# A change to a kernel

A Trainium2 kernel in Tile. Each change is traced through the code before it is run; then its result is given, and at the end why.

## The inputs

From the reference program:

~~~python
kernel_name = 'mk_pixart_seq_d1_seqx_r4_5fe24f'
~~~

The reference program's inputs, by name, type and shape:

~~~text
x: float32 [16, 256, 256]
cond_1024: float32 [16, 256]
ctx_1024: float32 [16, 256, 256]
L0_xcond_W_mod: float32 [256, 1536]
L0_xcond_b_mod: float32 [1536]
L0_xcond_W_qkv: float32 [256, 768]
L0_xcond_b_qkv: float32 [768]
L0_xcond_W_proj: float32 [256, 256]
L0_xcond_b_proj: float32 [256]
L0_xcond_W_qc: float32 [256, 256]
L0_xcond_b_qc: float32 [256]
L0_xcond_W_kvc: float32 [256, 512]
L0_xcond_b_kvc: float32 [512]
L0_xcond_W_cproj: float32 [256, 256]
L0_xcond_b_cproj: float32 [256]
L0_xcond_W_mlp1: float32 [256, 1024]
L0_xcond_b_mlp1: float32 [1024]
L0_xcond_W_mlp2: float32 [1024, 256]
L0_xcond_b_mlp2: float32 [256]
~~~

## The kernel

This version passes the check below. Parts that the changes do not touch are left out, as marked.

~~~python
from collections import defaultdict
from itertools import islice, zip_longest
from contextlib import ExitStack
import concourse.bass as bass
import concourse.tile as tile
from concourse import mybir
from concourse.masks import make_identity
from concourse._compat import with_exitstack
F32 = mybir.dt.float32
F32R = mybir.dt.float32r
AF = mybir.ActivationFunctionType
ALU = mybir.AluOpType
AX = mybir.AxisListType
P = 128
EPS = 1e-6
@with_exitstack
def pixart_block(
    ctx: ExitStack,
    tc: tile.TileContext,
    x, cond, ctxt,
    W_mod, b_mod, W_qkv, W_proj, b_proj, W_qc, W_kvc,
    W_cproj, b_cproj, W_mlp1, W_mlp2, b_mlp2, bias_rows,
    out,
):
    nc = tc.nc
    B, N, H = x.shape
    NH = 16
    HD = H // NH
    SCALE = HD ** -0.5
    NT = N // P
    KC = H // P
    MLP = W_mlp1.shape[1]
    NF = MLP // P
    class InOrder:
        def __init__(self, eng, on):
            self.eng, self.on = eng, on
        def __getattr__(self, op):
            f = getattr(self.eng, op)
            def issue(*a, **k):
                i = f(*a, **k)
                return tc.keep_in_program_order(i) if self.on else i
            return issue
    E_ = {'M': ((-46, -37, -26, -24, -20, -20, -18), (-24, -17, -10, -8, 1, 1, 1), (-3, 1, 4, 7, 9, 9, 9), (8, 11, 13, 15)), 'LN': {'s': 'pool', 'c': 'pool', 'q': 'pool'}, 'ON': (1, 1, 1), 'H': (7, 11, 14, 15), 'AP': 23, 'DV': (1, 2), 'E': (-14, -6, -2, 2), 'HP': (1, 0, 2), 'W1P': [(-9, 2), (-8, 2), (-7, 2), (-6, 2), (-4, 5), (-4, 7), (-3, 1), (-3, 5)], 'W2P': [(-4, 5), (-4, 7), (-3, 2), (-3, 4), (-3, 6), (-3, 7), (-2, 0), (-2, 2), (-2, 4), (-2, 6), (-1, 0)], 'PRE': 'z0qp z0kp load ld2 ld3 rest L0a L0b silu b9 brow turn b2 L0f scale hik lok T0t shift b1 T0h T0l hiq one0a loq hiv bk K0a K0m L1a L1n lov L2a L2b bq K0h K0x K0y L1e K0l K0s Q0a Q0m Q0h Q0x0 Q0y0a T1t Q0l Q0s0 Q0r ldm T1h V0a V0b z1qa T1l bv L2c z1kp L3a L3b L3p L3c K1a K1b', 'SL': {(-1, 0): 'Q1a Q1b K1x K1y K1l K1s', (-1, 1): 'T2t T2h T2p V1a Q1x Q1y Q1l Q1s', (-1, 2): 'V1b rest', (-1, 3): 'rest z2ka', (-1, 4): 'M0 rest one1 ld4', (-1, 5): 'K2a vone', (-1, 6): 'K2m z2qa', (-1, 7): 'cpm2 c1 one2', (0, 0): 'cpm0 rest', (0, 1): 'rest', (0, 4): 'rest', (1, 0): 'rest', (1, 2): 'rest', (1, 4): 'rest'}}
    PE = InOrder(nc.tensor, True)
    ACT, DVE, POOL, SP = (InOrder(e, True) for e in (nc.scalar, nc.vector, nc.gpsimd, nc.sync))
    const = ctx.enter_context(tc.tile_pool(name="const", bufs=1))
    work = ctx.enter_context(tc.tile_pool(name="work", bufs=2))
    dram = ctx.enter_context(tc.tile_pool(name="dram", bufs=2, space=bass.MemoryType.DRAM))
    psum = ctx.enter_context(tc.tile_pool(name="psum", bufs=2, space=bass.MemoryType.PSUM))
    LONG, SHORT = "gen", "tr"
    def ps_gen(name, tag=SHORT):
        return psum.tile([P, 512], F32, tag=tag, name=name, bufs=1 if tag == LONG else 3)
    zw = work.tile([P, 2, 256], F32, tag="R", name="zw", bufs=1)[:, 0]
    DVE.memset(zw, 0.0)
    wz = const.tile([P, P], F32, name="wz")
    DVE.memset(wz, 0.0)
    ident = const.tile([P, P], F32, name="ident")
    make_identity(nc, ident)
    mxs = const.tile([P, 4, 80], F32, name="mxs")
    POOL.memset(mxs, 0.0)
    mxs = [mxs[:, i] for i in range(4)]
    mhalf = const.tile([P, 2], F32, name="mhalf")
    POOL.memset(mhalf, -0.5)
    def gap(pool, n, name):
        pool.tile([P, n // 4], F32, tag=name, name=name, bufs=1)
    APART = 16
    big, qks = [], []
    for i in range(3):
        if i == 2:
            gap(const, 64, "gap_w2")
        t = const.tile([P, 16 * N + APART], F32R, name=f"big{i}")
        big.append(t[:, :16 * N].rearrange("p (s a n) -> p s a n", s=2, n=N))
        qks.append([t[:, c:c + 8 * N].rearrange("p (a n) -> p a n", n=N) for c in (0, 8 * N + APART)])
    vts = [const.tile([P, NT, NH, 32], F32, name=f"v{i}") for i in range(3)]
    wt = const.tile([P, 16 * H + 2 * APART], F32R, name="wself")
    wself = wt[:, :16 * H].rearrange("p (a h) -> p a h", h=H)
    wtok = wt[:, 8 * H + 2 * APART:].rearrange("p (a h) -> p a h", h=H)
    cb = const.tile([P, H], F32, name="cb")
    ones = cb[:8]
    DVE.memset(ones, 1.0)
    sw = work.tile([P, 2, 256], F32, tag="y", name="sw", bufs=1)
# ... lines 82 to 85 left out
    ct_ = work.tile([B, 2, H], F32, tag="qkh", name="c_sb", bufs=3)
# ... lines 87 to 89 left out
    X = {}
    def tok(ap, b):
        return ap[b].rearrange("(t p) h -> p t h", p=P)
    def load_x(b):
        X[b] = work.tile([P, NT, H], F32, tag="x", name=f"x_{b}", bufs=6)
        SP.dma_start(X[b], tok(x, b))
    brow = const.tile([32, P], F32, name="brow")
    def stage(w_ap, c0, name, tag="pt", bufs=5, t=None, q=SP):
        if t is None:
            t = work.tile([P, KC, H], F32, tag=tag, name=name, bufs=bufs)
        q.dma_start(t, w_ap[:, c0:c0 + H].rearrange("(k p) c -> p k c", p=P))
        return t
    def apart(w):
        return w.rearrange("p k (q c) -> p k c q", c=KC)
    def chunks_of(w):
        return w.rearrange("p k (c q) -> p k c q", c=KC)
    def split(hi, lo, src, eng=POOL, hp=0):
        (DVE, POOL, ACT)[E_['HP'][hp]].tensor_copy(hi, src) if E_['HP'][hp] < 2 else ACT.copy(hi, src)
        eng.tensor_tensor(lo, src, hi, ALU.subtract)
    def stage_rows(t, w_ap):
        for i in range(4):
            r = i % 2 * P + i // 2 * 64
            SP.dma_start(t[32 * i:32 * i + 32], w_ap[r:r + 64].rearrange("(g q) c -> q g c", q=32))
    def wtile(name, c):
        return [const.tile([P, KC, c], F32R, name=f"{name}{s}") for s in ("h", "l")]
# ... lines 115 to 118 left out
    cpT = const.tile([P, 12, B], F32, name="cpT")
    bqkv = const.tile([P, 6, B], F32, name="bqkv")
    sc1 = const.tile([P, 2, 2, B], F32, name="sc1")
    bT = const.tile([P, 32], F32, name="bT")
    bP = const.tile([P, 2, 2, KC], F32, name="bP")
    sT = const.tile([P, KC, B], F32, name="sT")
    gd = dram.tile([B, 4, H], F32, name="gd", bufs=1)
    cd = dram.tile([1, H], F32, name="cd", bufs=1)
    st = psum.tile([P, 2, 512], F32, tag="st", name="st", bufs=1)
    sp = psum.tile([P, 2, 512], F32, tag="s", name="s", bufs=1)
    spots = []
    def cols(dst, src, rhs, bias, name, stack=False, more=0.0):
        pst = st[:, len(spots) % 2, 2 * B * len(spots):]
        spots.append(name)
        n = 0
        for w in src:
            for t in range(w.shape[2] // P):
                for k in range(KC):
                    PE.matmul(pst[:, n * B:n * B + P], w[:, k, t::2] if stack else w[:, k, t * P:(t + 1) * P], rhs[:, k],
                              start=(k == 0), stop=(k == KC - 1))
                n += 1
        DVE.scalar_tensor_tensor(dst, pst[:, :n * B].rearrange("p (n b) -> p n b", b=B), more,
                                 bias.unsqueeze(2).to_broadcast([P, n, B]), ALU.add, ALU.add)
    def busy(n, where):
        for _ in range(n):
            PE.matmul(where[:, :P], zw[:, :P], zw[:, :P], start=True, stop=True)
    ts = [work.tile([P, 2, KC, H], F32, tag="pt", name=f"wf{i}", bufs=5) for i in range(3)]
    wm0, wm1, wk, wq, wv = (ts[i // 2][:, i % 2] for i in range(5))
    dummy = const.tile([P, 2], F32, name="dummy")
    def f_load():
        X[0] = work.tile([P, NT, H], F32, tag="x", name="x_0", bufs=6)
        ACT.dma_start(X[0], tok(x, 0))
        for i, r in enumerate((BQKV, BQC)):
            ACT.dma_start(bP[:, i], bias_rows[r:r + 4].rearrange("(s r) (q c) -> (r q) s c", r=2, c=KC))
        stage(W_mod, H, "", t=wm1)
        SP.dma_start(brow, bias_rows)
        stage(W_qkv, H, "", t=wk)
        stage(W_mod, 0, "", t=wm0)
        stage(W_qkv, 0, "", t=wq)
        load_x(1)
        stage(W_qkv, 2 * H, "", t=wv)
    def f_silu():
        ACT.activation(dummy, mhalf, AF.Tanh)
        ACT.activation(th, c_sb, AF.Tanh, scale=0.5)
        DVE.scalar_tensor_tensor(th, th, 1.0, c_sb, ALU.add, ALU.mult)
    def f_turn():
        pst = st[:, 1, 480:]
        for k in range(KC):
            PE.transpose(pst[:, k * B:(k + 1) * B], th[:, k * P:(k + 1) * P], ident[:B, :B])
        for dst in (sw[:, :, :B], sT):
            ACT.mul(dst, pst[:, :KC * B].rearrange("p (k b) -> p k b", k=KC), 0.5)
    def f_brow():
        pst = sp[:, 1, :32]
        PE.transpose(pst[:, :32], brow, ident[:32, :32])
        ACT.copy(bT, pst[:, :32])
    def f_scale():
        cols(sc1[:, 0], [wm1], sw, bT[:, BMOD + 2:BMOD + 4], "scale", more=1.0)
    def f_shift():
        cols(shT[:, :, :B], [wm0], sw, bT[:, BMOD:BMOD + 2], "shift")
    def f_b(i):
        w = (wq, wk, wv)[i]
        cols(bqkv[:, 2 * i:2 * i + 2], [w], shT, bP[:, 0, i] if i < 2 else bT[:, BQKV + 4:BQKV + 6],
             "b" + "qkv"[i], i < 2)
    def f_hi(i):
        src, dst = (wq, wk, wv)[i], (Wq, Wk, Wv)[i][0]
        if i < 2:
            src, dst = apart(src), chunks_of(dst)
        ACT.copy(dst, src)
    def f_lo(i):
        w = (Wq, Wk, Wv)[i]
        if i < 2:
            POOL.tensor_tensor(chunks_of(w[1]), apart((wq, wk)[i]), chunks_of(w[0]), ALU.subtract)
        else:
            POOL.tensor_tensor(w[1], wv, w[0], ALU.subtract)
    def f_mod_load():
        for k, w in ((0, wm0), (2, wm1)):
            stage(W_mod, (3 + k // 2) * H, "", t=w)
    def f_mod(k):
        pst = ps_gen(f"cpm{k}", SHORT)
        for n in range(KC):
            for i in range(KC):
                PE.matmul(pst[:, n * B:(n + 1) * B], (wm0, wm1)[k // 2][:, i, n * P:(n + 1) * P], sT[:, i],
                          start=(i == 0), stop=(i == KC - 1))
        DVE.tensor_tensor(cpT[:, 6 + k:8 + k], pst[:, :KC * B].rearrange("p (n b) -> p n b", b=B),
                          bT[:, BMOD + 6 + k:BMOD + 8 + k].unsqueeze(2).to_broadcast([P, KC, B]), ALU.add)
        if k:
            DVE.tensor_scalar(sc1[:, 1], cpT[:, 8:10], 1.0, None, ALU.add)
    def setup_rest():
        gb = work.tile([B, 2, 2, H], F32, tag="pt", name="gb", bufs=5)
        gA, bb = gb[:, 0], gb[:, 1]
        cs = work.tile([1, 2, H], F32, tag="xg", name="cs")
# ... lines 210 to 213 left out
        SP.dma_start(bc, b_cproj.partition_broadcast(1))
        wcp = stage(W_cproj, 0, "wcp_f", "x1", 6)
        yield
        pst = ps_gen("ps_ga")
# ... lines 218 to 243 left out
        yield
        wqc, wvc = stage(W_qc, 0, "wqc_f", "c", 2), stage(W_kvc, H, "wvc_f", "x1", 6)
        split(chunks_of(Wkc[0]), chunks_of(Wkc[1]), apart(wkc))
        yield
# ... lines 248 to 254 left out
    def layernorm(src, name):
        o = Box()
        def stats():
            o.st = work.tile([P, NT, 6], F32, tag="bnst", bufs=4, name=f"st_{name}")
            for t in range(NT):
                DVE.bn_stats(o.st[:, t], src()[:, t])
        def rstd(power=True):
            o.mv = work.tile([P, NT, 2], F32, tag="bnmv", bufs=4, name=f"mv_{name}")
            for t in range(NT):
                DVE.bn_aggr(o.mv[:, t], o.st[:, t])
            o.rs = work.tile([P, NT], F32, tag="rstd", bufs=4, name=f"rs_{name}")
            if power:
                o.pow()
        def pow():
            POOL.tensor_scalar(o.rs, o.mv[:, :, 1], EPS, None, ALU.add)
            POOL.tensor_tensor(o.rs, o.rs, mhalf, ALU.pow)
        def apply(eng=E_['LN'].get(name[0])):
            o.xn = work.tile([P, NT, H], F32, tag="xn", name=f"xn_{name}", bufs=3)
            for t in range(NT):
                if eng == "act":
                    ACT.activation(o.xn[:, t], src()[:, t], AF.Identity, bias=o.nb[:, t:t + 1],
                                   scale=o.rs[:, t:t + 1])
                else:
                    (DVE if eng == "dve" else POOL).tensor_scalar(
                        o.xn[:, t], src()[:, t], o.mv[:, t, 0:1], o.rs[:, t:t + 1],
                        ALU.subtract, ALU.mult)
        def apply_half(t, eng=POOL):
            if t == 0:
                o.xn = work.tile([P, NT, H], F32, tag="xn", name=f"xn_{name}", bufs=3)
                eng.tensor_scalar(o.xn[:, t], src()[:, t], o.mv[:, t, 0:1], o.rs[:, t:t + 1],
                                   ALU.subtract, ALU.mult)
            else:
                ACT.activation(o.xn[:, t], src()[:, t], AF.Identity, bias=o.nb[:, t:t + 1],
                               scale=o.rs[:, t:t + 1])
        def rstd_bias():
            rstd(False)
            o.nb = work.tile([P, NT], F32, tag="rstd", name=f"nb_{name}", bufs=4)
            DVE.tensor_scalar(o.nb, o.mv[:, :, 0], -1.0, None, ALU.mult)
            pow()
            POOL.tensor_tensor(o.nb, o.nb, o.rs, ALU.mult)
        o.rstd_bias = rstd_bias
        def apply_bias():
            o.nb = work.tile([P, NT], F32, tag="rstd", name=f"nb_{name}", bufs=4)
            DVE.scalar_tensor_tensor(o.nb, o.mv[:, :, 0], -1.0, o.rs, ALU.mult, ALU.mult)
        o.apply_half, o.apply_bias = apply_half, apply_bias
        def stat(t):
            if t == 0:
                o.st = work.tile([P, NT, 6], F32, tag="bnst", bufs=4, name=f"st_{name}")
            DVE.bn_stats(o.st[:, t], src()[:, t])
        o.steps, o.pow, o.stat = [stats, rstd, apply], pow, stat
        return o
    def transposed(src, name, scale=None, pool=False):
        o = Box()
        def place():
            o.ps = ps_gen(f"psT_{name}", SHORT)
        def turn(fs=range(KC)):
            if len(fs) == KC:
                place()
            for f in fs:
                for t in range(NT):
                    PE.transpose(o.ps[:, f * N + t * P:f * N + (t + 1) * P],
                                 src()[:, t, f * P:(f + 1) * P], ident)
        def half(h, behind=None):
            rows = slice(64 * h, 64 * h + 64)
            for f in range(KC):
                for t in range(NT):
                    c = f * N + t * P + 64 * h
                    i = PE.transpose(o.ps[:, c:c + 64], src()[rows, t, f * P:(f + 1) * P], ident[rows, rows])
                    if behind is not None:
                        tc.add_manual_dep(i.ins, behind.ins.name, mybir.DependencyInfo(
                            mybir.DependencyClass.Sync, mybir.DependencyReason.DATA), reason="lanes of one bank")
                        behind = None
                    yield i
        o.half = half
        def high():
            hi = work.tile([P, KC, N], F32R, tag="xTh", name=f"xTh_{name}", bufs=4)
            lo = work.tile([P, KC, N], F32R, tag="xTl", name=f"xTl_{name}", bufs=4)
            o.xT = (hi, lo)
            if scale is None:
                ACT.copy(hi.rearrange("p k n -> p (k n)"), o.ps)
            else:
                for f in range(KC):
                    ACT.activation(hi[:, f], o.ps[:, f * N:(f + 1) * N], AF.Identity, scale=scale[f])
        def low():
            hi, lo = o.xT
            if scale is None:
                DVE.tensor_tensor(lo.rearrange("p k n -> p (k n)"), o.ps,
                                  hi.rearrange("p k n -> p (k n)"), ALU.subtract)
            else:
                for f in range(KC):
                    DVE.scalar_tensor_tensor(lo[:, f], o.ps[:, f * N:(f + 1) * N], scale[f],
                                             hi[:, f], ALU.mult, ALU.subtract)
        def full():
            o.y = work.tile([P, KC, N], F32, tag="y", name=f"y_{name}", bufs=1)
            if scale is None:
                ACT.copy(o.y.rearrange("p k n -> p (k n)"), o.ps)
            else:
                for f in range(KC):
                    ACT.activation(o.y[:, f], o.ps[:, f * N:(f + 1) * N], AF.Identity, scale=scale[f])
        def rest_pool():
            hi, lo = o.xT
            POOL.tensor_tensor(lo, o.y, hi, ALU.subtract)
        def low_pool():
            full()
            rest_pool()
# ... lines 360 to 363 left out
        return o
    def mm3(dst, W, f, xT):
        n = 0
        for k in range(KC):
            for a, b in ((W[0], xT[0]), (W[0], xT[1]), (W[1], xT[0])):
                PE.matmul(dst, a[:, k, f * P:(f + 1) * P], b[:, k],
                          start=(n == 0), stop=(n == 3 * KC - 1))
                n += 1
    def mm3_tok(dst, xT, t, W, kn=KC, start=True, stop=True):
        n = 0
        for k in range(kn):
            for a, b in ((xT[0], W[0]), (xT[0], W[1]), (xT[1], W[0])):
                PE.matmul(dst, a[:, k, t * P:(t + 1) * P], b[:, k],
                          start=(start and n == 0), stop=(stop and n == 3 * kn - 1))
                n += 1
    def lane(o, half):
        rows = slice(half * 64, half * 64 + 64)
        for low in (False, True):
            for f in range(2):
                for k in range(KC):
                    for a, b in (((1, 0),) if low else ((0, 0), (0, 1))):
                        xT, W = o.src.xT, o.W
                        x_, w_ = xT[a][rows, k], W[b][rows, k]
                        if o.tok:
                            x_ = x_[:, f * P:(f + 1) * P]
# ... lines 389 to 393 left out
                        if half and o.behind:
                            tc.add_manual_dep(i.ins, o.behind.ins.name, mybir.DependencyInfo(
# ... lines 396 to 399 left out
    def begin_of(x):
        x.ps, x.fresh, x.behind = ps_gen(f"ps_{x.name}", LONG if x.tok else SHORT), True, None
    def side_by_side(x, y):
        return [lane(o, half) if o else iter(()) for half, o in enumerate((x, y))]
    def lanes(x, y):
        if x:
            begin_of(x)
        return zip_longest(*side_by_side(x, y))
    def uneven(pair, n0=12, n1=12):
        run(zip_longest(*(islice(p, n) for p, n in zip(pair, (n0, n1)))))
    def run(steps, n=12):
        for _ in islice(steps, n):
            pass
    def to_stack(W, src, bias, dst, which, name):
        o = Box()
        lo_row = (2, 1)[which]
        o.W, o.src, o.tok, o.name = W, src, False, name
        def first():
            o.ps = ps_gen(f"ps_{name}", SHORT)
            mm3(o.ps[:, 0:N], W, 0, src.xT)
        def third():
            mm3(o.ps[:, N:], W, 1, src.xT)
        def second():
            third()
            high()
        def high():
            o.hi = work.tile([P, KC, N], F32R, tag="qkh", name=f"h_{name}", bufs=3)
            for f in range(KC):
                i = ACT.activation(o.hi[:, f], o.ps[:, f * N:(f + 1) * N], AF.Identity, bias=bias[f])
                if f == 0:
                    o.copied = i
        def low():
            if name == "k0":
                gap(work, 64, "gap_l")
            o.lo = work.tile([P, KC, N], F32R, tag="qkl", name=f"l_{name}", bufs=3)
            if name == "k0":
                gap(work, 192 + 128, "gap_mx")
            for f in range(KC):
                DVE.scalar_tensor_tensor(o.lo[:, f], o.ps[:, f * N:(f + 1) * N], bias[f], o.hi[:, f],
                                         ALU.add, ALU.subtract)
        def low_pool():
            o.lo = work.tile([P, KC, N], F32R, tag="qkl", name=f"l_{name}", bufs=3)
            y = work.tile([P, KC, N], F32, tag="y", name=f"y_{name}", bufs=1)
            for f in range(KC):
                ACT.activation(y[:, f], o.ps[:, f * N:(f + 1) * N], AF.Identity, bias=bias[f])
            POOL.tensor_tensor(o.lo, y, o.hi, ALU.subtract)
        def send(part, q=SP):
            row = (0, 3 - lo_row, lo_row)[part]
            q.dma_start(dst[row:row + 4 * 31 + 1:4].bitcast(F32), (o.hi if part < 2 else o.lo).bitcast(F32))
        def send_some(part, gs, q=SP):
            row, src = (0, 3 - lo_row, lo_row)[part], o.hi if part < 2 else o.lo
            for g in gs:
                q.dma_start(dst[row:row + 4 * 31 + 1:4, 2 * g:2 * g + 2].bitcast(F32),
                            src[g:g + 4 * 31 + 1:4].bitcast(F32))
        o.send, o.send_some = send, send_some
        def low_shared():
            o.lo = work.tile([P, KC, N], F32R, tag="qkl", name=f"l_{name}", bufs=3)
            DVE.scalar_tensor_tensor(o.lo[:, 0], o.ps[:, 0:N], bias[0], o.hi[:, 0], ALU.add, ALU.subtract)
            y = work.tile([P, KC, N], F32, tag="y", name=f"y_{name}", bufs=1)[:, 1]
            ACT.activation(y, o.ps[:, N:], AF.Identity, bias=bias[1])
            o.y = y
        def low_rest():
            POOL.tensor_tensor(o.lo[:, 1], o.y, o.hi[:, 1], ALU.subtract)
        o.low_shared, o.low_rest = low_shared, low_rest
        o.parts = [first, second, low]
# ... lines 465 to 471 left out
    def to_v(W, src, vt, name):
        o = Box()
        o.W, o.src, o.tok, o.name = W, src, True, f"v_{name}"
        def first():
            o.ps = ps_gen(f"psv_{name}", LONG)
            mm3_tok(o.ps[:, 0:H], src.xT, 0, W)
        def second():
            mm3_tok(o.ps[:, H:], src.xT, 1, W)
            keep()
        def keep():
            ACT.copy(vt[:, :, :, 0:2 * HD:2], o.ps.rearrange("p (t h i) -> p t h i", t=NT, h=NH))
# ... lines 483 to 486 left out
    G = {}
    X2d = dram.tile([B, N, H], F32, name="x2d", bufs=1)
    def load(u):
        if u.kind == "s":
            load_x(u.b)
        else:
            u.ct = work.tile([P, NT, H], F32, tag="c", name=f"c_{u.b}")
            SP.dma_start(u.ct, tok(ctxt, u.b))
    def bc_t(ap):
        return ap.unsqueeze(1).to_broadcast([P, NT, H])
    def build_pre(u):
        b = u.b
        if u.kind == "s":
            ln = layernorm(lambda: X[b], f"s{b}")
            u.ln = [ln]
            T = transposed(lambda: ln.xn, f"s{b}", [sc1[:, 0, f, b:b + 1] for f in range(KC)])
            u.T = [T]
# ... lines 504 to 506 left out
        else:
            lc = layernorm(lambda: u.ct, f"c{b}")
            lx = layernorm(lambda: X1[b], f"q{b}")
            u.ln = [lc, lx]
            Tc = transposed(lambda: lc.xn, f"c{b}", pool=True)
            Tx = transposed(lambda: lx.xn, f"q{b}", pool=True)
            u.T = [Tc, Tx]
            u.K = to_stack(Wkc, Tc, [bP[:, 1, 1, f:f + 1] for f in range(KC)], u.k, 1, f"kc{b}")
            u.Q = to_stack(Wqc, Tx, [bP[:, 1, 0, f:f + 1] for f in range(KC)], u.q, 0, f"qc{b}")
            u.V = to_v(Wvc, Tc, u.v, f"c{b}")
    def build_post(u):
        b, name = u.b, f"{u.kind}{u.b}"
        W = Wp if u.kind == "s" else Wcp
        o = Box()
        def begin():
            if u.kind == "c":
                return
            G[b] = work.tile([P, 2, H], F32, tag="g", name=f"g_{b}", bufs=3)
            SP.dma_start(G[b].rearrange("p a h -> p (a h)"),
                         gd[b, 0:2].rearrange("a h -> (a h)").partition_broadcast(P))
        def gate():
            if u.kind == "c":
                return
            o.xg = work.tile([P, NT, H], F32, tag="xg", name=f"xg_{b}")
            POOL.tensor_tensor(o.xg, X[b], bc_t(G[b][:, 1]), ALU.add)
        def pull_sums(G):
            if G == 0:
                o.U = work.tile([P, KC, N], F32, tag="U", name=f"U_{name}")
                o.S = work.tile([P, 32], F32, tag="S", name=f"S_{name}")
            SP.dma_start(o.S[64 * G:64 * G + 64], u.oT[1:98:32, G])
        def pull_values(G):
            SP.dma_start(o.U[64 * G:64 * G + 64], u.oT[0:P - 1:2, G])
        def pull(G):
            pull_sums(G)
            pull_values(G)
        o.pull_sums, o.pull_values = pull_sums, pull_values
        def recip():
            DVE.reciprocal(o.S, o.S)
        def spread():
            o.rd = dram.tile([2, 4, 2 * N], F32, tag="rd", name=f"rd_{name}")
            SP.dma_start(o.rd, o.S)
        def back():
            o.R = work.tile([P, KC, N], F32, tag="R", name=f"R_{name}", bufs=1)
            SP.dma_start(o.R, o.rd.rearrange("g h n -> (g h) n").unsqueeze(1).to_broadcast([8, HD, 2 * N]))
        def norm(eng=POOL):
            eng.tensor_tensor(o.U, o.U, o.R, ALU.mult)
        aT = Box()
        def high(eng=POOL):
            aT.xT = [work.tile([P, KC, N], F32R, tag=f"xT{c}", name=f"xT{c}_a{name}", bufs=4) for c in "hl"]
            eng.tensor_copy(aT.xT[0], o.U)
        def low(eng=POOL):
            eng.tensor_tensor(aT.xT[1], o.U, aT.xT[0], ALU.subtract)
        def proj(t, tag=LONG):
            if t == 0:
                o.ps = ps_gen(f"psP_{name}", tag)
            mm3_tok(o.ps[:, t * H:(t + 1) * H], aT.xT, t, W)
        def end():
            t1 = work.tile([P, NT, H], F32, tag="t1", name=f"t1_{name}")
            o.t1 = t1
            ACT.copy(t1.rearrange("p t h -> p (t h)"), o.ps)
        def add():
            t1 = o.t1
            if u.kind == "s":
                POOL.tensor_tensor(t1, t1, bc_t(G[b][:, 0]), ALU.mult)
                X1[b] = work.tile([P, NT, H], F32, tag="x1", name=f"x1_{b}", bufs=6)
                POOL.tensor_tensor(X1[b], o.xg, t1, ALU.add)
            else:
                POOL.tensor_tensor(t1, t1, X1[b], ALU.add)
                o.out = t1
        def store():
            if u.kind == "c":
                SP.dma_start(tok(X2d, b), o.out)
        o.W, o.src, o.tok, o.name = W, aT, True, f"P_{name}"
# ... lines 580 to 583 left out
    def heads(g):
        return [(par, 2 * g + j) for j in range(2) for par in range(2)]
    turn_of_s = [0]
    def s_tile(u, g, par, t, bank=None, home=sp):
# ... lines 588 to 598 left out
        mx, a = place_of_max(u, g)
        if alone or apart:
            src = home[bank] if apart else sp[:, bank]
            DVE.tensor_reduce(mx[:, par, a, t], src.rearrange("p (j n) -> p j n", j=2),
# ... lines 603 to 607 left out
    def place_of_max(u, g):
        four = lambda w: w[:, :16].rearrange("p (r a t) -> p r a t", r=2, a=4)
        if u.n == 0 and g < 4:
            return four(mxs[2 + g // 2]), slice(2 * (g % 2), 2 * (g % 2) + 2)
        if g in (1, 2):
            return four(mxs[u.n % 2]), slice(2 * g - 2, 2 * g)
        w = mxs[2 + (u.n - (g == 0)) % 2][:, :16].rearrange("p (i r a t) -> p i r a t", i=2, r=2, a=2)
        return w[:, int(g == 0)], slice(0, 2)
    def m_part(u, hf):
        pst = ps_gen(f"psm_{u.n}_{hf}", SHORT)[:16, :P]
        PE.transpose(pst, mxs[2 + hf][:, :16], ident)
        m_row(pst, (u, 4 * hf, 4))
    def m_half(w, pst, h):
        rows = slice(64 * h, 64 * h + 64)
        return PE.transpose(pst[:w.shape[1], rows], w[rows], ident[rows, rows])
    def m_row(pst, *parts, late=False):
        m = work.tile([16, P], F32R, tag="m", name="m", bufs=1)
        ACT.mul(m[:pst.shape[0]], pst, -1.0)
        row, sends = 0, []
        for u, pair, n in parts:
            sends.append(lambda u=u, pair=pair, n=n, row=row: SP.dma_start(
                u.q[63:P:64, pair:pair + n, :].bitcast(F32), m[row:row + 4 * n].bitcast(F32)))
            row += 4 * n
        for f in sends[:1 if late else 2]:
            f()
        return sends[1:] if late else []
    def t_part(u, pair, par):
        for c in range(NT):
            PE.matmul(st[:, par, c * N:(c + 1) * N],
                      u.k[par * 64:par * 64 + 64, pair, c * P:(c + 1) * P],
                      u.q[par * 64:par * 64 + 64, pair, :], start=True, stop=True)
            if c == 0:
                yield
        yield
    def exp(u, pair):
        u.pt[pair] = work.tile([P, 2, NT, N], F32, tag="pt", name=f"pt_{u.n}_{pair}", bufs=5)
        ACT.activation(u.pt[pair].rearrange("p r c n -> p (r c n)"), st.rearrange("p r n -> p (r n)"),
                       AF.Exp, scale=SCALE)
    later = []
    def exps():
        for f in later:
            f()
        later.clear()
    def in_turn(*pieces):
        for _ in range(2):
            for f in pieces:
                next(f)
    banks = {}
    def bank_of(u, g):
        banks[u.n, g] = ps_gen(f"o_{u.n}_{g}", SHORT)
    def begin_o(u, g):
        if u.at_g != g:
            u.at_g = g
            if (u.n, g) not in banks:
                bank_of(u, g)
            u.po = banks[u.n, g].rearrange("p (g n) -> p g n", g=2)
    def av_part(u, g):
        if g % 2 == 0:
            begin_o(u, g)
        for c in range(NT):
            for h in range(4):
                par, pair = h // 2, 2 * g + h % 2
                PE.matmul(u.po[h * 32:(h + 1) * 32, g % 2], u.v[:, c, par * 8 + pair], u.pt[pair][:, par, c],
                          start=(c == 0), stop=(c == NT - 1), tile_position=(0, h * 32))
        if g == 3:
            o_out(u, 1)
    def o_out(u, half):
        if True:
            if half == 0:
                u.oT = work.tile([P, 2, 2, N], F32, tag="oT", name=f"oT_{u.n}", bufs=1)
            ACT.copy(u.oT[:, half].rearrange("p g n -> p (g n)"), u.po.rearrange("p g n -> p (g n)"))
    AHEAD = 5
    seq = [("s", b) for b in range(AHEAD)]
    for b in range(B):
        if b + AHEAD < B:
            seq.append(("s", b + AHEAD))
        seq.append(("c", b))
    units = []
    for n, (kind, b) in enumerate(seq):
        u = Box()
        u.n, u.kind, u.b = n, kind, b
        u.v = vts[n % 3]
        u.q, u.k = qks[n % 3]
        u.pt = {}
        u.ready, u.at_g = False, None
        units.append(u)
    nu = len(units)
    M = {}
    order = [0] + list(range(2, B)) + [1]
    def mlp_load(b):
        m = M[b] = Box()
        m.h, m.hT = {}, {}
        m.xt = work.tile([P, NT, H], F32, tag="x", name=f"x2_{b}", bufs=6)
        SP.dma_start(m.xt, tok(X2d, b))
        m.ln = layernorm(lambda: m.xt, f"m{b}")
    def mlp_bias(b):
        POOL.tensor_tensor(M[b].xt, M[b].xt, bc_t(cb), ALU.add)
    def mlp_stats(b):
        M[b].ln.steps[0]()
        M[b].ln.steps[1]()
    def mlp_apply(b):
        M[b].ln.steps[2]("pool" if b < 2 else "dve")
    def mlp_residual(b):
        m = M[b]
        m.g = work.tile([P, 2, H], F32, tag="g", name=f"gm_{b}", bufs=3)
        SP.dma_start(m.g.rearrange("p a h -> p (a h)"),
                     gd[b, 2:4].rearrange("a h -> (a h)").partition_broadcast(P))
        m.xg = work.tile([P, NT, H], F32, tag="xg", name=f"xmg_{b}")
        DVE.tensor_tensor(m.xg, m.xt, bc_t(m.g[:, 1]), ALU.add)
    def mlp_T(b):
        m = M[b]
        pst = m.ps = ps_gen(f"psT_m{b}", SHORT if b == 2 else LONG)
        for f in range(KC):
            for t in range(NT):
                PE.transpose(pst[:, f * N + t * P:f * N + (t + 1) * P],
                             m.ln.xn[:, t, f * P:(f + 1) * P], ident)
    def mlp_xT(b, f):
        m = M[b]
        if f == 0:
            m.y = work.tile([P, KC, N], F32, tag="y", name=f"xTf_m{b}", bufs=1)
            m.xT = [work.tile([P, KC, N], F32R, tag=f"xT{c}", name=f"xT{c}_m{b}", bufs=4) for c in "hl"]
        y, (hi, lo), src = m.y, m.xT, m.ps[:, f * N:(f + 1) * N]
        DVE.tensor_scalar(y[:, f], src, sc1[:, 1, f, b:b + 1], cpT[:, 6 + f, b:b + 1], ALU.mult, ALU.add)
        if b not in E_['DV']:
            ACT.activation(hi[:, f], src, AF.Identity, bias=cpT[:, 6 + f, b:b + 1], scale=sc1[:, 1, f, b:b + 1])
        elif f == KC - 1:
            DVE.tensor_copy(hi, y)
        if f == KC - 1:
            (DVE if b else POOL).tensor_tensor(lo, y, hi, ALU.subtract)
    def mlp_x0(b):
        mlp_xT(b, 0)
    def mlp_x1(b):
        mlp_xT(b, 1)
    NCH = NF // 2
    def in_values(i, t):
        return vts[i][:, t].rearrange("p h i -> p (h i)").rearrange("p (j n) -> p j n", j=2)
    def mlp_first(b, c, park=None):
        ph = ps_gen(f"ph_{b}_{c}", SHORT).rearrange("p (j n) -> p j n", j=2)
        for j in range(2):
            mm3(ph[:, j], W1, 2 * c + j, M[b].xT)
        if park is not None:
            if isinstance(park[0], str):
                kept = work.tile([P, 2, N], F32, tag=park[0], name=f"hk_{b}_{c}", bufs=park[1])
            else:
                kept = in_values(*park)
            for j in range(2):
                f = BM1 + 2 * c + j
                if b or c == NCH - 1:
                    DVE.tensor_scalar(kept[:, j], ph[:, j], bT[:, f:f + 1], None, ALU.add)
                else:
                    ACT.activation(kept[:, j], ph[:, j], AF.Identity, bias=bT[:, f:f + 1])
            ph = kept
        M[b].h[c] = ph
    def mlp_ahead(b, c):
        ph = M[b].h.pop(c)
        hf = work.tile([P, 2, N], F32, tag="pt", name=f"hf_{b}_{c}", bufs=5)
        hh, hl = (big[0][:, i, 2 * c:2 * c + 2] for i in range(2))
        ACT.activation(hf, ph, AF.Gelu_apprx_tanh)
        yield
        ACT.activation(hh, ph, AF.Gelu_apprx_tanh)
        POOL.tensor_tensor(hl, hf, hh, ALU.subtract)
        M[b].hT[c] = (hh, hl)
        yield
    def mlp_gelu(b, c):
        if c in M[b].hT:
            return
        ph = M[b].h.pop(c)
        hf = work.tile([P, 2, N], F32, tag="pt", name=f"hf_{b}_{c}", bufs=5)
        hh = work.tile([P, 2, N], F32R, tag="qkh", name=f"hh_{b}_{c}", bufs=3)
        hl = work.tile([P, 2, N], F32R, tag="qkl", name=f"hl_{b}_{c}", bufs=3)
        for dst in (hf, hh):
            if b < 2:
                ACT.activation(dst, ph, AF.Gelu_apprx_tanh)
                continue
            for j in range(2):
                f = BM1 + 2 * c + j
                ACT.activation(dst[:, j], ph[:, j], AF.Gelu_apprx_tanh, bias=bT[:, f:f + 1])
        POOL.tensor_tensor(hl, hf, hh, ALU.subtract)
        M[b].hT[c] = (hh, hl)
    def mlp_second(b, c):
        m = M[b]
        hT = m.hT.pop(c)
        if c == 0:
            m.po = [(sp, st)[order.index(b) % 2][:, t, :H] for t in range(NT)]
        for t in range(NT):
            mm3_tok(m.po[t], hT, t, [W2[0][:, 2 * c:2 * c + 2], W2[1][:, 2 * c:2 * c + 2]],
                    kn=2, start=(c == 0), stop=(c == NCH - 1))
        if c == NCH - 1 and b == order[-1]:
            mlp_last(b)
        elif c == NCH - 1:
            t1 = work.tile([P, NT, H], F32, tag="t1", name=f"mt_{b}")
            for t in range(NT):
                DVE.tensor_tensor(t1[:, t], m.po[t], m.g[:, 0], ALU.mult)
            y = work.tile([P, NT, H], F32, tag="x1", name=f"y_{b}", bufs=6)
            DVE.tensor_tensor(y, m.xg, t1, ALU.add)
            SP.dma_start(tok(out, b), y)
    def mlp_last(b):
        m = M[b]
        t1 = work.tile([P, NT, H], F32, tag="t1", name=f"mt_{b}")
        y = work.tile([P, NT, H], F32, tag="x1", name=f"y_{b}", bufs=6)
        for t in range(NT):
            DVE.tensor_tensor(t1[:, t], m.po[t], m.g[:, 0], ALU.mult)
            DVE.tensor_tensor(y[:, t], m.xg[:, t], t1[:, t], ALU.add)
            SP.dma_start(tok(out, b)[:, t], y[:, t])
    W1P, W2P = E_['W1P'], E_['W2P']
    W1 = [wself[:, 8 * i:8 * i + 8].rearrange("p (k c) h -> p k (c h)", k=KC) for i in range(2)]
    W2 = [big[2][:, 0], big[2][:, 1]]
    def mlp_w1():
        wf = []
        SP.dma_start(cb, cd[0].partition_broadcast(P))
        for j in range(4):
            wf.append(stage(W_mlp1, j * H, f"w1_{j}", "x", 6))
            yield
        for j in range(4):
            c = slice(j * H, (j + 1) * H)
            split(W1[0][:, :, c], W1[1][:, :, c], wf[j], hp=1)
            yield
    def mlp_w2():
        wgm = stage(W_mod, 5 * H, "wgm", "g", 3)
        gB, bb = [work.tile([B, 2, H], F32, tag="c", name=n) for n in ("gB", "bb2")]
        SP.dma_start(bb[:, 0], b_mod[5 * H:6 * H].partition_broadcast(B))
        SP.dma_start(bb[:, 1], b_mlp2.partition_broadcast(B))
        yield
        wf = []
        for j in range(4):
            wf.append(work.tile([P, 2, H], F32, tag="x", name=f"w2_{j}", bufs=6))
            SP.dma_start(wf[j], W_mlp2[j * H:(j + 1) * H].rearrange("(k p) c -> p k c", p=P))
            yield
        pst = ps_gen("ps_gm")
        for k in range(KC):
            PE.matmul(pst[:B, :H], sT[:, k], wgm[:, k], start=(k == 0), stop=(k == KC - 1))
        yield
# ... lines 840 to 848 left out
    at = defaultdict(list)
    w1, w2, rest = mlp_w1(), mlp_w2(), setup_rest()
    u0, u1 = units[:2]
    def one_rows(i, q=SP):
        for par in range(2):
            q.dma_start(qks[i][1][par * 64 + 63:par * 64 + 64].bitcast(F32), ones)
    u2 = units[2]
    word = {}
    for n, v in (("0", u0), ("1", u1), ("2", u2)):
        for c in "KQV":
            o = getattr(v, c)
            for k, f in zip("abc", o.steps):
                word[c + n + k] = f
        for k, f in zip("abc", v.ln[0].steps):
            word["L" + n + k] = f
        word["L" + n + "n"] = v.ln[0].rstd_bias
        word["L" + n + "f"] = lambda v=v: (v.ln[0].apply_bias(), v.ln[0].apply_half(0, DVE), v.ln[0].apply_half(1))
        word["L" + n + "e"] = lambda v=v: v.ln[0].steps[2]("act")
        word["T" + n + "a"] = lambda v=v: (v.T[0].turn(), v.T[0].high())
        word["T" + n + "b"] = v.T[0].low
# ... lines 869 to 903 left out
    u3 = units[3]
    for k, f in zip("abpc", (u3.ln[0].steps[0], lambda: u3.ln[0].steps[1](False), u3.ln[0].pow, u3.ln[0].steps[2])):
        word["L3" + k] = f
    word["ldm"], word["cpm0"], word["cpm2"] = f_mod_load, lambda: f_mod(0), lambda: f_mod(2)
# ... lines 908 to 910 left out
    for n, f in (("load", f_load), ("silu", f_silu), ("turn", f_turn), ("brow", f_brow),
                 ("scale", f_scale), ("shift", f_shift)):
        word[n] = f
    for i in range(3):
        for n, f in (("b", f_b), ("hi", f_hi), ("lo", f_lo)):
            word[n + "qkv"[i]] = lambda f=f, i=i: f(i)
    for w in E_['PRE'].split():
# ... lines 918 to 920 left out
    ACT.on, POOL.on, SP.on = E_['ON']
    at_end = defaultdict(list)
    def end(p, f, *a):
        at_end[p // 16 - 1, p % 16].append(lambda: f(*a))
    for b, ps in enumerate(E_['M']):
        for p, f in zip(ps, (mlp_load, mlp_bias, mlp_stats, mlp_apply, mlp_T, mlp_x0, mlp_x1)):
            end(p, f, b)
    for c, p in enumerate(E_['E']):
        end(p, mlp_first, 0, c, ((2, 0), (2, 1), ("x1", 6), (0, 0))[c])
    for c, p in enumerate(E_['H']):
        end(p, mlp_first, 1, c, (("c", 2), ("x1", 6))[c // 2])
    def unit(n):
        return units[n] if 0 <= n < nu else None
# ... lines 934 to 947 left out
    held = {}
    def after(a, b):
        tc.add_manual_dep(a.ins, b.ins.name, mybir.DependencyInfo(
            mybir.DependencyClass.Sync, mybir.DependencyReason.DATA), reason="lanes of one bank")
    def in_order(*steps):
        for f in steps:
            i = next(f)
        return i
    def halves(T, pair):
        t, (q, v) = T.half(0), pair
        uneven(pair, 4, 4)
        last = in_order(v, t, t, v, t, t)
        mark = SP.nop()
        after(mark, last)
        uneven(pair, 5, 4)
        held["T"] = T.half(1, mark), q
    def spare(n, gate=True):
        p1, _, p3 = (v and v.post for v in map(unit, (n - 1, n - 2, n - 3)))
        if p3 and not p3.added:
            p3.add()
        if p1 and gate:
            p1.gate()
    def beat(n, k):
# ... lines 971 to 1022 left out
        def between():
            if k == 1 and T0:
                uneven(held["QV"], 1, 1)
            if k == 5 and T1:
                uneven(held["KP"], 1, 1)
        visit(n, k, between=between)
        turns = k == 2 and T0 or k == 6 and T1
        if turns:
            t, q = held["T"]
# ... lines 1032 to 1058 left out
        elif k == 1:
# ... lines 1060 to 1075 left out
            if lc:
                lc.ln[0].stat(0)
            if lx:
                if lx.b in (0, B - 1):
                    lx.ln[1].steps[0]()
                lx.ln[1].steps[1]()
                lx.ln[1].steps[2]()
        elif k == 2:
            exps()
# ... lines 1085 to 1088 left out
            if ls:
                ls.ln[0].steps[0]()
            elif prev:
                p1.recip()
                p1.spread()
            if lc:
                lc.ln[0].stat(1)
            if not (q3 and q3.kind == "c"):
                spare(n)
# ... lines 1098 to 1117 left out
            if lx and n == nu - 4:
                lx.T[0].parts[2]()
        elif k == 4:
            exps()
            if alone:
                p2.end()
            if cur:
                av_part(cur, 1)
                if T1 and not alone:
                    o_out(cur, 0)
            if q2:
                if shared and q3.kind == "s":
                    q2.Q.low_shared()
                    q2.Q.low_rest()
                else:
                    q2.Q.low()
                q2.Q.send_low()
            if q3 and q3.kind == "c":
                if n < nu - 4:
                    q3.T[0].rest_pool()
                spare(n, not lc)
        elif k == 5:
            exps()
            if q3 and p2:
                if T1:
                    halves(T1, held["KP"])
                    for f in held.pop("m", ()):
                        f()
                else:
                    uneven(held["KP"], 11, 11)
            else:
                run(lanes(q3 and q3.K, (None if alone else p2) if n else q2.V))
            if cur and (alone or not T1):
                o_out(cur, 0)
            for l_ in (lc, ls):
                if l_:
                    l_.ln[0].steps[1]()
                    l_.ln[0].steps[2]()
                    l_.ready = True
            if prev:
                p1.back()
        elif k == 6:
            exps()
            if lx:
                lx.T[1].high()
            if cur:
                if n < 7:
                    cur.post.begin()
                av_part(cur, 2)
                cur.post.pull(0)
            if q3 and p2:
                q3.vk = lanes(q3.V, q3.K)
                run(q3.vk, 0 if T1 else 1)
            if p3 and not nxt:
                p3.store()
            if lx:
                if lc:
                    p1.gate()
                    if not late:
                        lc.ln[1].steps[0]()
        elif k == 7:
            exps()
            if lx:
                lx.T[1].parts[2]()
            if nxt:
                after(m_half(w, cur.po[:, 1, :P], 1), held["mark"])
            run(q3.vk if q3 and p2 else lanes(q3 and q3.V, q3 and q3.K))
            if nxt:
                m_row(cur.po[rows_, 1, :P], *parts)
                if p3 and n > nu - 5:
                    p3.store()
            if late:
                p2.add()
                p2.added = True
            elif lc and not lx:
                lc.ln[1].steps[0]()
            if n == 0:
                load(unit(5))
            if n == nu - 1:
                p2.add()
                p2.store()
    for n in range(-1, nu):
        ACT.on = E_['ON'][0] or n >= nu - 1
        for k in range(8):
            beat(n, k)
            for f in at[n, k]:
                f()
            if (n - nu, k) in W1P:
                next(w1, None)
            if (n - nu, k) in W2P:
                next(w2, None)
            for q in (2 * k, 2 * k + 1):
                for f in at_end[n - nu, q]:
                    f()
    last = units[-1]
    ACT.activation(dummy, mhalf, AF.Gelu_apprx_tanh)
    av_part(last, 3)
    o, o1 = last.post, units[-2].post
    pst = iter([lambda: o.pull(1), lambda: [f(DVE) for f in (o1.norm, o1.high, o1.low)],
                lambda: (o.recip(), o.spread()), lambda: o1.proj(0, SHORT), lambda: o1.proj(1),
                lambda: (o1.end(), o1.add(), o1.store(), o.back()), lambda: None,
                o.norm, o.high, o.low, lambda: None,
                lambda: o.proj(0, SHORT), lambda: o.proj(1), lambda: (o.end(), o.add(), o.store())])
    chunks = [(b, c) for b in order for c in range(NCH)]
    own = len(chunks) - NCH
    ahead = (f for c in range(NCH) for f in mlp_ahead(1, c))
    mlp_first(*chunks[4])
    mlp_gelu(*chunks[0])
    next(pst)()
    mlp_first(*chunks[5])
    next(pst)()
    for i, (b, c) in enumerate(chunks):
        ACT.on = i < E_['AP']
        if i + 1 < len(chunks):
            mlp_gelu(*chunks[i + 1])
        if c == 0 and 1 < b < B - 1:
            mlp_T(b + 1)
            mlp_x0(b + 1)
            mlp_x1(b + 1)
        if i > 3 and i + 2 < own:
            mlp_first(*chunks[i + 2])
        if i > 0:
            mlp_second(*chunks[i - 1])
        for _, f in zip(range(1), pst):
            f()
        if 7 < i < E_['AP'] and i % 2 == 0:
            next(ahead)
        if c == 0 and 1 < b < B - 2:
            mlp_bias(b + 2)
            mlp_stats(b + 2)
            mlp_apply(b + 2)
        if c == 2 and b != order[-1]:
            mlp_residual(b)
        if c == 3 and b == order[-2]:
            mlp_residual(order[-1])
        if c == 2 and b != 1 and (b or 1) + 3 < B:
            mlp_load((b or 1) + 3)
    mlp_second(*chunks[-1])
_P = 'L0_xcond_'
_INS = ['x', 'cond_1024', 'ctx_1024'] + [_P + n for n in (
    'W_mod', 'b_mod', 'W_qkv', 'W_proj', 'b_proj', 'W_qc', 'W_kvc',
    'W_cproj', 'b_cproj', 'W_mlp1', 'W_mlp2', 'b_mlp2')] + ['bias_rows']
_OUTS = [((16, 256, 256), 'float32')]
def _layout(inputs):
    import numpy as _np
    def heads_inner(a):
        s = a.shape
        return a.reshape(s[:-1] + (s[-1] // 128, 8, 16)).swapaxes(-1, -2).reshape(s)
    a = {n: _np.asarray(v) for n, v in inputs.items()}
    for n, c in (("qkv", 512), ("qc", 256), ("kvc", 256)):
        for k in ("W_", "b_"):
            k = _P + k + n
            a[k] = _np.concatenate([heads_inner(a[k][..., :c]), a[k][..., c:]], axis=-1)
    a["bias_rows"] = _np.concatenate(
        [a[_P + n].reshape(-1, 128) for n in ("b_mod", "b_qkv", "b_qc", "b_kvc", "b_mlp1")])
    return {n: _np.ascontiguousarray(v) for n, v in ((n, a[n]) for n in _INS)}
def kernel(**inputs):
    import numpy as _np
    import concourse.bacc as _bacc
    import concourse.tile as _tile
    from concourse import mybir as _mybir
    from concourse.bass_utils import run_bass_kernel_spmd as _run
    nc = _bacc.Bacc("TRN2", target_bir_lowering=False, num_devices=1)
    arrays, args = {}, []
    for name, a in _layout(inputs).items():
        arrays[f"in_{name}_dram"] = a
        args.append(nc.dram_tensor(f"in_{name}_dram", a.shape, _mybir.dt.from_np(a.dtype), kind="ExternalInput").ap())
    for i, (shape, dtype) in enumerate(_OUTS):
        dt = _mybir.dt.from_np(_np.dtype(dtype))
        args.append(nc.dram_tensor(f"out_{i}_dram", shape, dt, kind="ExternalOutput").ap())
    with _tile.TileContext(nc, schedule_with_timeline_sim=True) as tc:
        pixart_block(tc, *args)
    r = _run(nc, [arrays], core_ids=[0])
    return r.results[0]["out_0_dram"]
~~~

## The check

Each version is built for the chip and then run in the instruction-level simulator with its race detector on. The run must end, and the outputs must be finite and agree with the reference within bounds. A version can fail by a data race, a semaphore race, a deadlock, NaN or inf, wrong values, a read of memory that it has not written, or a refusal by the build. The simulator fills memory that was never written with NaN and refuses most reads of bytes that still belong to an earlier tile. Tile gives a tile its slot at its first write; tiles of one tag take their slots in the order in which the code first writes them, while other ready work may be reordered; a deadlock over slots is found when the kernel is built.

## Change 1, to the kernel above

~~~diff
--- before.py
+++ after.py
@@ -721,6 +721,27 @@
             for t in range(NT):
                 PE.transpose(pst[:, f * N + t * P:f * N + (t + 1) * P],
                              m.ln.xn[:, t, f * P:(f + 1) * P], ident)
+    def mlp_turn(b):
+        m = M[b]
+        z = work.tile([P, 2, KC * N], F32, tag="oT", name=f"z_m{b}", bufs=1)[:, 0]
+        m.xt_ = work.tile([P, KC * N], F32, tag="xn", name=f"xt_m{b}", bufs=3)
+        DVE.transpose(z.rearrange("p (f t x) -> p f t x", f=KC, t=NT),
+                      m.ln.xn.rearrange("p t (f x) -> p f t x", f=KC))
+        z = z.rearrange("p (a j c) -> p a j c", a=KC * NT, j=4)
+        to = m.xt_.rearrange("p (a i c) -> p a i c", a=KC * NT, i=4)
+        for i in range(4):
+            for j in range(4):
+                SP.dma_start(to[32 * j:32 * j + 32, :, i], z[32 * i:32 * i + 32, :, j])
+    def mlp_split(b, f):
+        m = M[b]
+        if f == 0:
+            m.y = work.tile([P, KC, N], F32, tag="y", name=f"xTf_m{b}", bufs=1)
+            m.xT = [work.tile([P, KC, N], F32R, tag=f"xT{c}", name=f"xT{c}_m{b}", bufs=4) for c in "hl"]
+        y, (hi, lo), src = m.y, m.xT, m.xt_[:, f * N:(f + 1) * N]
+        for dst in (y, hi):
+            ACT.activation(dst[:, f], src, AF.Identity, bias=cpT[:, 6 + f, b:b + 1], scale=sc1[:, 1, f, b:b + 1])
+        if f == KC - 1:
+            DVE.tensor_tensor(lo, y, hi, ALU.subtract)
     def mlp_xT(b, f):
         m = M[b]
         if f == 0:
@@ -1230,10 +1251,12 @@
         ACT.on = i < E_['AP']
         if i + 1 < len(chunks):
             mlp_gelu(*chunks[i + 1])
+        if i == 0:
+            mlp_turn(3)
+        if c == NCH - 1 and b != 1 and (b or 1) + 2 < B:
+            mlp_split((b or 1) + 2, 0)
         if c == 0 and 1 < b < B - 1:
-            mlp_T(b + 1)
-            mlp_x0(b + 1)
-            mlp_x1(b + 1)
+            mlp_split(b + 1, 1)
         if i > 3 and i + 2 < own:
             mlp_first(*chunks[i + 2])
         if i > 0:
@@ -1246,6 +1269,8 @@
             mlp_bias(b + 2)
             mlp_stats(b + 2)
             mlp_apply(b + 2)
+        if c == 1 and 1 < b < B - 2:
+            mlp_turn(b + 2)
         if c == 2 and b != order[-1]:
             mlp_residual(b)
         if c == 3 and b == order[-2]:
~~~

### Trace

1. The diff, hunk by hunk.
 - New `mlp_turn(b)`: one half of a [P, 2, 512] tile of tag "oT" (bufs 1), a [P, 512] tile of tag "xn" (bufs 3), one `DVE.transpose`, sixteen SP DMAs.
 - New `mlp_split(b, f)`: tags "y" (1) and "xTh"/"xTl" (4), two ACT activations per f, one DVE subtract.
 - Loop: `mlp_turn(3)` at i = 0; `mlp_split(.., 0)` at c == 3; `mlp_split(b + 1, 1)` replaces `mlp_T`, `mlp_x0`, `mlp_x1`; the PSUM tile of those calls goes.
 - Loop: `mlp_turn(b + 2)` at c == 1 for 1 < b < 14.

2. Chunk numbers. B = 16, NCH = 4 (four E entries; MLP is 1024, NF 8), `order` = 0, 2..15, 1. So b = 0 is i = 0..3, b = 2 is 4..7, b = 3 is 8..11, b = 15 is 56..59, b = 1 is 60..63, and `own` = 60.

3. Does every b get turn, split 0 and split 1, in that order?
 - First: `mlp_turn(3)` at i = 0; i = 3 has b = 0, `(b or 1) + 2` = 3, so split(3, 0); i = 4 has split(3, 1). The first reader is `mlp_first(*chunks[8])` at i = 6.
 - Next: i = 4 applies the layernorm of 4, i = 5 turns 4, i = 7 split(4, 0), i = 8 split(4, 1), read at i = 10.
 - Last: b = 13 turns 15 at c == 1, splits (15, 0) at c == 3 since 15 < 16; b = 14 does split(15, 1). At b = 14, c == 3 the sum is 16, so nothing; b = 15 and b = 1 are excluded.
 Items 0, 1 and 2 keep their `mlp_T`, `mlp_x0`, `mlp_x1` entries in `E_['M']`. The sets match.

4. Who writes `M[3].ln.xn` before i = 0? The fourth `M` row is (8, 11, 13, 15): load, bias, stats, apply, with 15 giving `at_end[-1, 15]`, the last beat. It is issued before the final loop. For 4, `mlp_load` falls at i = 2 and `mlp_apply` at i = 4, ahead of the turn at i = 5.

5. Index arithmetic of the turn. The input view is "p t (f x) -> p f t x": [128, 2, 2, 128], element strides 128, 256, 1. The output view is the same shape, contiguous, 512 elements. The DVE transposes 32x32 blocks independently, as the Trainium skill's VectorE page states. So z[32i+u, a, j, c] = xn[32i+c, t, 128f+32j+u] with a = (f, t).
 The wanted place is feature row 32j+u, column f*256 + t*128 + 32i + c, which is `to[32*j+u, a, i, c]`. The DMA is `to[32 * j:32 * j + 32, :, i]` from `z[32 * i:32 * i + 32, :, j]`. For i = 1, j = 2: rows 64..95, block 1, from rows 32..63, block 2. That agrees, and sixteen (i, j) pairs cover all 128 rows and 512 columns once. `src = m.xt_[:, f * N:(f + 1) * N]` reads the same order that `mlp_T` put in PSUM.

6. Operand rules. The transpose is SBUF to SBUF, F32 both sides, partition start 0 on both, 128 partitions, innermost run 128, a multiple of 32. Each operand has three free dims. The Trainium skill does not say how a builder treats a block transpose with several free dims; each block of 32 stays inside one 128-run, so no block straddles a stride. The DMAs take partitions from dim 0 only, 32 rows by 4 by 32 words in 128-byte runs: 128 runs each, far below 65,535 per engine, no cast. ACT reads SBUF with [P, 1] scale and bias that the old `mlp_xT` also named.

7. Slot of "oT". `oT` is [P, 2, 2, 256] F32, 4096 bytes; the new tile is [P, 2, 512], 4096 bytes. No growth. With one slot, z for 3 needs the last `u.oT` finished: `o.pull(1)` is the first `pst` entry, called by the first `next(pst)()` before the loop; `pull(0)` was at k == 6. Both precede the transpose in the code. z for 4 at i = 5 waits for the DMAs of i = 0. Only half 0 is written and only half 0 is read.

8. Slots of "xn", three of 2048 bytes, same size as [P, 2, 256]. First-write order: xn2, xn3, xt3 (i = 0), xn4 (i = 4), xt4 (i = 5), xn5 (i = 8), xt5 (i = 9). xn1 was read by its `mlp_T` at position 1 and xn2 at position 9, so xt3 and xn4 have homes. xt4 can use xn3's slot, released by the i = 0 transpose. xn5 can use xt3's, whose last read is split(3, 1) at i = 4, placed above `mlp_apply(4)`. Each release is issued earlier than the write that waits for it.

9. "y" and "xT". y for 3 is written at i = 3 and last read by the subtract at i = 4; no printed code between takes tag "y" (the y in `mlp_second` is tag "x1"). xT order is m1, m2, o1, m3 (i = 3), o (i = 6, `pst` entry 8), m4 (i = 7), m5 (i = 11). m4 and m5 reuse m2's pair, last read by `mlp_first(2, 3)` at i = 5, and o1's, read by `o1.proj` at i = 1 and 2; m6 at i = 15 reuses m3's, read last at i = 9. The earlier allocation does not overtake a reader.

10. Could the in-order queues form a cycle? SP at i = 0: pull(1), sixteen DMAs waiting for the DVE transpose, then the spread. The DVE transpose waits for xn3 and pull(1), and follows o1's norm, high and low, whose inputs were issued earlier. ACT at i = 3 waits for those DMAs; the DVE subtract at i = 4 waits for ACT. Every wait points backwards in code order, so no loop over engines closes.

11. Ordering and values. The new accesses are on Tile tiles, so the dependence transpose to DMA to ACT to DVE to PE is tracked, DMA completion by semaphore rather than by queue position. y and hi come from the same affine; y is full F32, hi is F32R, and `lo` is their difference, so the three-product matmul keeps its accuracy. Both f halves are written before the `f == KC - 1` subtract. Identity needs no table beyond Gelu's, since cheap functions sit in every set. Removing the PSUM tile only removes pressure on tag "gen".

12. Weighing. No printed line leads to a fault. The riskiest new access is the multi-dimensional block transpose into z followed by the sixteen DMAs; its index mapping is closed by `to[32 * j:32 * j + 32, :, i]` against `z[32 * i:32 * i + 32, :, j]`. Residual doubt is the builder's acceptance of that transpose shape. The forecast is that the version passes.

Verdict before the run: it passes the check (chance of passing: 77 in 100).

### Result

The version passed the check.

## Why change 1 passed

A near version deadlocked:

~~~text
DeadlockException: Deadlock detected!
Tile z_m3_10770 (needed by I-10772, InstStreamTranspose from kernel.py::40) is waiting for a slot of tag 'c' of pool 'work' (bufs=2); all of that tag's slots are held by hk_1_0_10583, hk_1_1_10640.
Tile ph_2_3_10941 (needed by I-10942, InstMatmult from kernel.py::40) is waiting for a slot of tag 'tr' of pool 'psum' (bufs=3); all of that tag's slots are held by ph_2_1_10746, ph_2_2_10889, psP_c14_10810.
If the tiles on a line above must be live at the same time, raise bufs= for their tag or give some of them another tag.
  line 1313, in kernel: with _tile.TileContext(nc, schedule_with_timeline_sim=True) as tc:
~~~

From that version to this one:

~~~diff
--- before.py
+++ after.py
@@ -724,6 +724,6 @@
     def mlp_turn(b):
         m = M[b]
-        z = work.tile([P, KC * N], F32, tag="c", name=f"z_m{b}")
-        m.xt_ = work.tile([P, KC * N], F32, tag="x1", name=f"xt_m{b}", bufs=6)
+        z = work.tile([P, 2, KC * N], F32, tag="oT", name=f"z_m{b}", bufs=1)[:, 0]
+        m.xt_ = work.tile([P, KC * N], F32, tag="xn", name=f"xt_m{b}", bufs=3)
         DVE.transpose(z.rearrange("p (f t x) -> p f t x", f=KC, t=NT),
                       m.ln.xn.rearrange("p t (f x) -> p f t x", f=KC))
~~~

The riskiest choice is where `mlp_turn(3)` at i = 0 gets its slots. The line that keeps it right is `z = work.tile([P, 2, KC * N], F32, tag="oT", ...bufs=1)[:, 0]`: the previous holder, the last unit's `u.oT`, is read out by `pull(0)` at k == 6 and by `pull(1)`, the first `next(pst)()`, both issued before the turn. `xt_` in "xn" likewise follows a tile already read.

The near version took tag "c", and the message names its holders: `hk_1_0` and `hk_1_1`, parked by `mlp_first` with `("c", 2)`. Only `mlp_ahead` reads these, under `7 < i < E_['AP'] and i % 2 == 0`: `hk_1_0`'s last read is issued at i = 10.

The message's second line likely follows like this. `ACT.on` holds ACT in program order while i < 23, so the split activations of i = 3, waiting for z through the DMAs, stand ahead of `o1.end()` at i = 3 and the gelu of (2, 1) at i = 4. Hence `psP_c14` and `ph_2_1` keep their "tr" slots, `ph_2_2` too, and `ph_2_3` (i = 5) gets none. The reads at i = 8 and 10 stand behind that ACT work. Deciding rule, from code and message: on a queue held in program order, a slot's release must not be issued behind work that waits for that slot.

The trace in hindsight. The forecast was right. Steps 7, 8 and 10 decided it: the "oT" holder is emptied by pulls issued before the loop, each "xn" slot's last read precedes the write that needs it, and the queue waits point backwards. The recounted chunk indices, block mapping and byte sizes hold. In step 9, `pst` entry 8 is counted from 0 (`o.high` is the ninth entry). The result settles step 6's doubt for this builder and simulator: the transpose with several free dims was accepted. Step 12 called that transpose the riskiest access, whereas the near version's run broke on slot choice. No step rested on a left-out line, except that steps 8 and 9 take it that the beats after m1's xT write first write no further tile of their tags, and parts of `beat` are left out. Behaviour on a chip: not run.

To carry over. When a new tile borrows an existing pool tag, find where the tag's current holders are last read, parked tiles included, and check that this read is not issued behind work, on an in-order queue, that needs the new tile.
